# A change to a kernel

A Trainium2 kernel in raw Bass. Each change is traced through the code before it is run; then its result is given, and at the end why.

## The inputs

From the reference program:

~~~python
kernel_name = 'mk_macaron_d2_jaxref_r8_3e36d1'
~~~

The reference program's inputs, by name, type and shape:

~~~text
L0_attn_x: float32 [8, 256, 128]
L0_attn_Wqkv: float32 [384, 128]
L0_attn_Wout: float32 [128, 128]
L0_attn_bout: float32 [128]
L0_ffn_gate_w: float32 [128, 8]
L0_ffn_w1: float32 [8, 128, 512]
L0_ffn_w2: float32 [8, 512, 128]
L1_attn_W_q: float32 [128, 128]
L1_attn_b_q: float32 [128]
L1_attn_W_k: float32 [128, 128]
L1_attn_b_k: float32 [128]
L1_attn_W_v: float32 [128, 128]
L1_attn_b_v: float32 [128]
L1_attn_W_o: float32 [128, 128]
L1_attn_b_o: float32 [128]
L1_attn_rel_k_table: float32 [5, 8]
L1_attn_rel_v_table: float32 [5, 8]
L1_ffn_gate_W: float32 [8, 128]
L1_ffn_w1_e: float32 [8, 128, 512]
L1_ffn_w3_e: float32 [8, 128, 512]
L1_ffn_w2_e: float32 [8, 512, 128]
L1_ffn_w1_s: float32 [8, 128, 64]
L1_ffn_w3_s: float32 [8, 128, 64]
L1_ffn_w2_s: float32 [8, 64, 128]
~~~

## The kernel

This version passes the check below. Parts that the changes do not touch are left out, as marked.

~~~python
from contextlib import ExitStack
import numpy as np
import concourse.bass as bass
from concourse import mybir
FP32 = mybir.dt.float32
BF16 = mybir.dt.bfloat16
FP32R = mybir.dt.float32r
I32 = mybir.dt.int32
U32 = mybir.dt.uint32
ALU = mybir.AluOpType
ACT = mybir.ActivationFunctionType
AX = mybir.AxisListType
P = 128
B, S, D = 8, 256, 128
TPB = S // P
T = B * TPB
# ... lines 17 to 21 left out
GROUP = 4
TOP = 2
ROW = D + 2
BLOCKS = (T * P * TOP + E * (P - 1)) // P
FETCH = 3
FETCHES = BLOCKS // FETCH
SLOTS = 16
# ... lines 29 to 32 left out
H, HD = 16, 8
# ... lines 34 to 36 left out
class Net:
    def __init__(self, nc, ctx):
# ... lines 39 to 60 left out
        self.best = self.sb("best8", [B * E, 8])
# ... lines 62 to 65 left out
        self.xload = [self.sem(f"x_loaded_{g}") for g in range(T // GROUP)]
# ... lines 67 to 71 left out
        views, at = {}, 0
# ... lines 73 to 90 left out
class Landed:
    def __init__(self, net, name, many):
        self.sem, self.base = net.shared(name)
        net.counts[name] = self.base + 16 * many
    def at(self, n):
        return self.base + 16 * n
class Chain:
    def __init__(self, eng, sem, base=0):
        self.eng, self.sem, self.base, self.n = eng, sem, base, 0
    def __call__(self, ins):
        ins.then_inc(self.sem, 1)
        self.n += 1
        return self.base + self.n
    def then_wait(self, ins):
        self.eng.wait_ge(self.sem, self(ins))
class Tally:
    def __init__(self, net, name, per, turns=B):
        self.sem, self.base = net.shared(name)
        self.new = self.base == 0
        self.per = per
        net.counts[name] = self.base + turns * per
    def prime(self, eng):
        if self.new:
            eng.sem_inc(self.sem, 1)
    def at(self, n, k):
        return n * self.per + (self.base + k + 1)
class Spread:
    def __init__(self, net, name):
        self.net = net
        self.first = net.ready is None
        self.own = net.sem(f"{name}_stats_steps")
        self.var_ready = net.sem(f"{name}_var_ready")
        self.rstd_ready = net.sem(f"{name}_rstd_ready")
    def vector(self, dve, g):
        net, v = self.net, self.net.nc.vector
        tiles = range(g * GROUP, (g + 1) * GROUP)
        if self.first:
            dve.wait_ge(net.xload[g], 16)
        for t in tiles:
            ins = v.bn_stats(net.stats[:, t, :], net.x[:, t, :])
        ins.then_inc(self.own, 1)
        dve.wait_ge(self.own, 2 * g + 1)
        for t in tiles:
            ins = v.bn_aggr(net.mv[:, t, :], net.stats[:, t, :])
        ins.then_inc(self.own, 1)
        dve.wait_ge(self.own, 2 * g + 2)
        at = slice(g * GROUP, (g + 1) * GROUP)
        v.tensor_scalar_add(net.vareps[:, at], net.mv[:, at, 1], EPS).then_inc(self.var_ready, 1)
    def gpsimd(self, pool):
        net = self.net
        for g in range(T // GROUP):
            pool.wait_ge(self.var_ready, g + 1)
            at = slice(g * GROUP, (g + 1) * GROUP)
            net.nc.gpsimd.tensor_tensor(net.rstd[:, at], net.vareps[:, at], net.minus_half[:, at],
                                        ALU.pow).then_inc(self.rstd_ready, 1)
    def wait(self, dve, g):
        dve.wait_ge(self.rstd_ready, g + 1)
class Front:
    def __init__(self, net, name, gate_w, loaded, normed, split=False):
        self.net, self.gate_w, self.loaded, self.normed, self.split = net, gate_w, loaded, normed, split
        groups = T // GROUP
        self.spread = Spread(net, name)
        self.xn = Tally(net, "front_xn", groups, 1)
        self.xnT_psum = Tally(net, "front_xnT_psum", groups, 1)
        self.xnT = Tally(net, "front_xnT", groups, 1)
        self.logits = Tally(net, "front_logits", 1, 1)
        self.logit = Tally(net, "front_logit", 1, 1)
        self.exps = Tally(net, "front_exps", 1, 1)
        if split:
            self.lower = Tally(net, "front_lower", T // GROUP, 1)
    def vector(self, dve, chain, between=lambda g: None):
        net, v = self.net, self.net.nc.vector
        def lower(g):
            at = slice(g * GROUP * P, (g + 1) * GROUP * P)
            dve.wait_ge(self.xnT.sem, self.xnT.at(0, g + 1))
            v.tensor_tensor(net.xnT_lower[:, at], net.xnT[:, at], net.xnT_upper[:, at],
                            ALU.subtract).then_inc(self.lower.sem, 1)
        self.spread.vector(dve, 0)
        for g in range(T // GROUP):
            if (g + 1) * GROUP < T:
                self.spread.vector(dve, g + 1)
            self.spread.wait(dve, g)
            for t in range(g * GROUP, (g + 1) * GROUP):
                ins = normalise(net, self.normed[:, t, :], t)
            ins.then_inc(self.xn.sem, 1)
            between(g)
            if self.split and g:
                lower(g - 1)
        if self.split:
            lower(T // GROUP - 1)
        dve.wait_ge(self.logits.sem, self.logits.at(0, 1))
        lg = net.bank[7][:, 0:T * E].rearrange("p (t e) -> p t e", e=E)
        chain.then_wait(v.reduce_max(net.rmax[:, :], lg, AX.X))
        v.tensor_tensor(net.logit[:, :, :], lg, net.rmax[:, :].unsqueeze(2).to_broadcast([P, T, E]),
                        ALU.subtract).then_inc(self.logit.sem, 1)
# ... lines 186 to 188 left out
        chain.then_wait(v.tensor_tensor(net.prob[:, :, :], net.prob[:, :, :],
                                        net.rsum[:, :].unsqueeze(2).to_broadcast([P, T, E]), ALU.mult))
    def scalar(self, act, between=lambda g: None):
        net, nc = self.net, self.net.nc
        width = GROUP * P
        for g in range(T // GROUP):
# ... lines 195 to 203 left out
    def tensor(self, pe):
        net, nc = self.net, self.net.nc
        groups = T // GROUP
        for g in range(groups + 1):
            if g < groups:
                pe.wait_ge(self.xn.sem, self.xn.at(0, g + 1))
                for q in range(GROUP):
                    ins = nc.tensor.transpose(net.bank[g][:, q * P:(q + 1) * P],
                                              self.normed[:, g * GROUP + q, :], net.ident[:, :])
# ... lines 213 to 217 left out
            for t in range((g - 1) * GROUP, g * GROUP):
# ... lines 219 to 222 left out
    at = slice(t, t + 1) if isinstance(t, int) else bass.ds(t, 1)
    return net.nc.vector.tensor_scalar(dst, net.x[:, at, :].rearrange("p a d -> p (a d)"), net.mv[:, at, 0],
                                       net.rstd[:, at], ALU.subtract, ALU.mult)
class ExpertChoice:
    def __init__(self, net, name, gate_w, w1, w2, loaded):
        self.net, self.w1, self.w2 = net, w1, w2
        self.before = net.ready
# ... lines 230 to 238 left out
        pairs = B // 2
# ... lines 240 to 245 left out
        self.spread = Tally(net, "choice_spread", E, pairs)
# ... lines 247 to 253 left out
        net.ready = (self.added.sem, self.added.at(pairs, 0))
    def turns(self, eng, prepare, experts):
        prepare(0)
        for i in range(B // 2):
            experts(i, i + 1 < B // 2)
    def vector(self, dve):
        net, v = self.net, self.net.nc.vector
# ... lines 261 to 264 left out
        for t in (self.front.xn, self.front.logit, self.router_steps, self.picked, self.routed, self.prepared,
                  self.split_steps, self.selector,
                  self.spread, self.summed, self.added):
            t.prime(dve)
        chain = Chain(dve, self.router_steps.sem, self.router_steps.at(0, 0))
        self.front.vector(dve, chain)
        by_half = net.gate[:, :, :].rearrange("p t e -> p (t e)").rearrange("p (a n e) -> p n a e", a=TPB, n=B)
        chain.then_wait(v.tensor_copy(by_half, net.prob[:, :, :].rearrange("p (n a) e -> p n a e", a=TPB)))
        dve.wait_ge(self.probT_psum.sem, self.probT_psum.at(0, 1))
        chain.then_wait(v.tensor_copy(net.probT[:, :], net.bank[7][0:B * E, 256:512]))
# ... lines 275 to 286 left out
        for k, dst in enumerate((net.gate, net.pos)):
            src = net.bank[7][:, k * T * E:(k + 1) * T * E].rearrange("p (a n e) -> p n a e", a=TPB, n=B)
# ... lines 289 to 292 left out
        def prepare_tile(i, q):
# ... lines 294 to 297 left out
            step = 2 * q
            normalise(net, net.xnq[:, q, :], t).then_inc(self.split_steps.sem, 1)
            dve.wait_ge(self.split_steps.sem, self.split_steps.at(i, step + 1))
            v.tensor_copy(net.xnq_upper[:, q, :], net.xnq[:, q, :]).then_inc(self.split_steps.sem, 1)
            pos = net.pos[:, at, :].rearrange("p a e -> p (a e)")
            v.tensor_tensor(net.pick[:, q, :, :], pos.unsqueeze(2).to_broadcast([P, E, CAP]),
                            net.numbers[:, :].unsqueeze(1).to_broadcast([P, E, CAP]), ALU.is_equal)
            dve.wait_ge(self.split_steps.sem, self.split_steps.at(i, step + 2))
# ... lines 306 to 317 left out
        def spread(i, e):
            dve.wait_ge(self.bcast.sem, self.bcast.at(i, e + 1))
            dve.wait_ge(self.combined.sem, self.combined.at(i, max(e - 3, 0)))
            v.tensor_scalar(net.back[:, e % 4, :], net.bank[6 + e % 2][:, 0:S], net.number_col[:, :], None,
                            ALU.is_equal).then_inc(self.spread.sem, 1)
# ... lines 323 to 336 left out
        def experts(i, more):
            for e in range(E + 2):
                if e == E and more:
                    select(i + 1)
                if e < E:
                    spread(i, e)
# ... lines 343 to 353 left out
    def gpsimd(self, pool):
        self.front.spread.gpsimd(pool)
    def scalar(self, act):
        net, nc = self.net, self.net.nc
        for t in (self.front.xnT, self.front.exps, self.xgT, self.hidden, self.ycopied):
            t.prime(act)
# ... lines 360 to 383 left out
    def tensor(self, pe):
        net, nc, mm = self.net, self.net.nc, self.net.nc.tensor.matmul
        if not self.before:
            pe.wait_ge(net.const, 4)
        for t in (self.front.xnT_psum, self.front.logits, self.probT_psum, self.turned, self.gathered, self.bcast,
                  self.up, self.down, self.combined):
            t.prime(pe)
# ... lines 391 to 393 left out
        for tt in range(TPB):
            ins = nc.tensor.transpose(net.bank[7][0:B * E, 256 + tt * P:256 + (tt + 1) * P],
                                      pr[:, tt * B * E:(tt + 1) * B * E], net.ident[:, :])
        ins.then_inc(self.probT_psum.sem, 1)
        pe.wait_ge(self.picked.sem, self.picked.at(0, 1))
        for k, src in enumerate((net.gateT, net.posT)):
            for tt in range(TPB):
                ins = nc.tensor.transpose(net.bank[7][:, (k * TPB + tt) * B * E:(k * TPB + tt + 1) * B * E],
                                          src[:, tt * P:(tt + 1) * P], net.ident[0:B * E, 0:B * E])
# ... lines 403 to 405 left out
        def gather(i):
            pe.wait_ge(self.spread.sem, self.spread.at(i, 0))
# ... lines 408 to 415 left out
        def broadcast(i, e):
# ... lines 417 to 419 left out
            pe.wait_ge(self.spread.sem, self.spread.at(i, max(e - 1, 0)))
# ... lines 421 to 435 left out
        def combine(i, e):
            pe.wait_ge(self.ycopied.sem, self.ycopied.at(i, e + 1))
            pe.wait_ge(self.spread.sem, self.spread.at(i, e + 1))
# ... lines 439 to 457 left out
def choice_buffers(net):
    rows, pairs = B * E, B // 2
# ... lines 460 to 463 left out
    net.shared_upper = net.late_rounded[:, net.choice_at + CHOICE_WORDS - 2 * F:]
    net.rowsels = v["row_selectors"].rearrange("r (i m) -> r i m", i=pairs)
    net.rowsel, net.posTb, net.posT = v["row_selector"], v["pick_number_T_bf16"], v["pick_number_T"]
    net.probT, net.leftT, net.gateT = v["prob_T"], v["left_T"], v["gate_T"]
    net.pos = v["pick_number"].rearrange("p (t e) -> p t e", e=E)
    net.y = v["pick_results"].rearrange("p (a d) -> p a d", a=2)
    net.xnq = net.prod2[:, :, :, :].rearrange("p a b d -> p (a b) d")
    net.pick = net.xnT_upper.rearrange("p (q e k) -> p q e k", q=4, e=E)
    parts = net.xnT_lower[:, 0:2 * 4 * D].rearrange("p (i q d) -> p i q d", i=2, q=4)
    net.xnq_upper, net.xnq_lower = parts[:, 0], parts[:, 1]
    third = net.choice_at // 3
    net.back = net.late[:, third:2 * third].rearrange("p (a k) -> p a k", a=4)
    net.xgT = net.late[:, 2 * third:3 * third].rearrange("p (e b k) -> p e b k", e=E, b=2)
    net.numbers = net.sb("numbers_row", [P, CAP])
    net.number_col = net.sb("numbers_column", [P, 1])
    net.choice_steps = net.sem("choice_constants_steps")
    net.choice_const = net.sem("choice_constants_ready")
def choice_constants(net, pool):
# ... lines 482 to 491 left out
    for i in range(B // 2):
        part = view[:, i * E:(i + 1) * E, :, :]
        ins = g.affine_select(out=part, in_=part, compare_op=ALU.is_equal, fill=0.0, base=-2 * E * i,
# ... lines 495 to 499 left out
    at = BLOCKS * ROW
    net.rows = v["block_rows"][:, 0:T * TOP * ROW].rearrange("p (t k w) -> p t k w", t=T, k=TOP)
    net.back_rows = v["block_rows"][:, 0:T * TOP * D].rearrange("p (t k d) -> p t k d", t=T, k=TOP)
    net.block_rows = v["block_rows"].rearrange("p (b w) -> p b w", b=BLOCKS)
    net.block_T = net.late_rounded[:, at:at + 4 * P].rearrange("p (i s k) -> p i s k", i=2, s=2)
    net.results = net.xnT[:, 0:SLOTS * D].rearrange("p (s d) -> p s d", s=SLOTS)
    net.hidden = net.hid[:, 0].rearrange("p (s f) k -> p s (f k)", s=2)
    net.hiddenT = net.hid[:, 1].rearrange("p (s f) k -> p s f k", s=2)
    net.place = net.sb("row_places", [P, T, TOP], U32)
    net.chosen = net.sb("chosen_bf16", [P, T, E], BF16)
    net.blocks = net.sb("blocks_by_expert", [P, E])
    net.block_end = net.sb("block_ends", [P, E])
    net.expert_of = net.sb("expert_of_block", [1, BLOCKS], I32)
    net.before_it = net.sb("tokens_before", [P, P], BF16)
    net.every = net.sb("tokens_all", [P, P], BF16)
    net.resume = net.sb("scan_resume", [P, E, T])
    net.block_sizes = net.sb("block_sizes", [P, T])
    net.block_numbers = net.sb("block_numbers", [1, BLOCKS])
    net.empty_row = net.sb("empty_row", [P, ROW])
    net.token_steps = net.sem("token_constants_steps")
    net.token_const = net.sem("token_constants_ready")
# ... lines 521 to 534 left out
class TokenChoice:
    def __init__(self, net, name, gate_w, whole, lower, upper, loaded):
        self.net, self.loaded = net, loaded
        (self.w1, self.w3, self.w2), self.lower = whole, lower
        self.uppers = upper
        self.before = net.ready
# ... lines 541 to 557 left out
        self.numbered = Tally(net, "tokens_rows_numbered", 1 + T // GROUP, 1)
# ... lines 559 to 568 left out
        slots = [len(range(s, BLOCKS, SLOTS)) for s in range(SLOTS)]
        self.sent = Landed(net, "rows_sent", T * TOP)
        self.fetched = [Landed(net, f"blocks_fetched_{n}", 1) for n in range(FETCHES)]
        self.returned = [Landed(net, f"block_returned_{s}", slots[s]) for s in range(SLOTS)]
        self.back = [Landed(net, f"results_back_{g}", 1) for g in range(T // GROUP)]
        self.added = Tally(net, "tokens_added", 2 * (T // GROUP), 1)
        net.ready = (self.added.sem, self.added.at(1, 0))
    def share(self, who, g):
        groups = T // GROUP
        if who == "scalar":
            return range(g * 2 * NE // groups, (g + 1) * 2 * NE // groups)
        last = 2 * NE - BY_POOL
        return range(g * last // groups, (g + 1) * last // groups)
# ... lines 582 to 589 left out
    def sync_first(self, sp):
        sp.wait_ge(self.net.token_const, 1)
        rows = self.sorted_rows.rearrange("(b p) w -> p b w", p=P)
        sp.dma_start(rows, self.net.empty_row[:, :].unsqueeze(1).to_broadcast([P, BLOCKS, ROW])
                     ).then_inc(self.emptied, 16)
    def sync(self, sp):
        net = self.net
# ... lines 597 to 604 left out
        for g, landed in enumerate(self.back):
            at = slice(g * GROUP, (g + 1) * GROUP)
            sp.dma_start(net.back_rows[:, at, :, :].rearrange("p t k d -> p t (k d)"), results[:, at, :]
                         ).then_inc(landed.sem, 16)
    def vector(self, dve):
        net, v = self.net, self.net.nc.vector
# ... lines 611 to 614 left out
        for t in (self.front.xn, self.front.lower, self.front.logit, self.router_steps, self.selected, self.placed,
                  self.experts, self.gated, self.out, self.rows_lower, self.added):
            t.prime(dve)
# ... lines 618 to 658 left out
        groups = T // GROUP
        for g in range(groups):
            at = slice(g * GROUP, (g + 1) * GROUP)
# ... lines 662 to 666 left out
        self.add_back(dve, groups - 1, 2 * groups - 1)
    def add_back(self, dve, g, steps):
        net, at = self.net, slice(g * GROUP, (g + 1) * GROUP)
# ... lines 670 to 673 left out
    def token_choice(self, dve, chain):
        net, v = self.net, self.net.nc.vector
# ... lines 676 to 696 left out
        chain(v.tensor_tensor(by_expert[2], by_expert[1][:, :, T - 1:T].to_broadcast([P, E, T]),
                              net.block_sizes[:, :].unsqueeze(1).to_broadcast([P, E, T]), ALU.is_gt))
# ... lines 699 to 703 left out
        chain.then_wait(v.scalar_tensor_tensor(by_expert[0], net.blocks[:, :].unsqueeze(2).to_broadcast([P, E, T]),
# ... lines 705 to 713 left out
        chain.then_wait(v.tensor_tensor(by_tile[2], by_tile[1], later[:, :].unsqueeze(2).to_broadcast([P, T, E]),
# ... lines 715 to 719 left out
        after = net.v[0:1, :, :, :].rearrange("p a b d -> p (a b d)")[:, 0:BLOCKS * E].rearrange("p (n e) -> p n e", e=E)
        chain.then_wait(v.tensor_tensor(after, net.block_numbers[:, :].unsqueeze(2).to_broadcast([1, BLOCKS, E]),
                                        net.block_end[0:1, :].unsqueeze(1).to_broadcast([1, BLOCKS, E]), ALU.is_ge))
# ... lines 723 to 726 left out
    def gpsimd(self, pool):
        net, g = self.net, self.net.nc.gpsimd
        self.numbered.prime(pool)
        self.front.spread.gpsimd(pool)
        g.iota(net.rows[:, :, :, D:D + 1].bitcast(I32).rearrange("p t k w -> p t (k w)"), [[TOP * P, T], [1, TOP]],
               base=0, channel_multiplier=TOP).then_inc(self.numbered.sem, 1)
        for n in range(T // GROUP):
            at = slice(n * GROUP, (n + 1) * GROUP)
            pool.wait_ge(self.front.xn.sem, self.front.xn.at(0, n + 1))
            g.tensor_copy(net.rows[:, at, 1, 0:D], net.rows[:, at, 0, 0:D]).then_inc(self.numbered.sem, 1)
        if self.splits:
            for k in range(2 * NE - BY_POOL, 2 * NE):
                self.lower_weight(pool, net.nc.gpsimd, k)
        pool.wait_ge(self.emptied, 16)
        pool.wait_ge(self.numbered.sem, self.numbered.at(1, 0))
        pool.wait_ge(self.placed.sem, self.placed.at(0, 1))
        for t in range(T):
            for k in range(TOP):
                g.indirect_dma_start(self.sorted_rows, bass.IndirectOffsetOnAxis(ap=net.place[:, t, k:k + 1], axis=0),
                                     net.rows[:, t, k, :], None).then_inc(self.sent.sem, 16)
        for b in range(BLOCKS):
            slot = b % SLOTS
            pool.wait_ge(self.out.sem, self.out.at(0, self.first_block + b + 1))
            where = net.block_rows[:, b, D:D + 1].bitcast(U32)
            g.indirect_dma_start(self.result_rows, bass.IndirectOffsetOnAxis(ap=where, axis=0),
                                 net.results[:, slot, :], None, bounds_check=T * P * TOP - 1,
                                 oob_is_err=False).then_inc(self.returned[slot].sem, 16)
    def scalar(self, act):
        net, nc = self.net, self.net.nc
        for t in (self.front.xnT, self.front.exps, self.act, self.hidT, self.rows_upper):
            t.prime(act)
        if self.splits:
            self.weights_upper.prime(act)
# ... lines 760 to 790 left out
    def tensor(self, pe):
        net, nc, mm = self.net, self.net.nc, self.net.nc.tensor.matmul
        if not self.before:
            pe.wait_ge(net.const, 4)
        for t in (self.front.xnT_psum, self.front.logits, self.counted, self.up, self.turned, self.down, self.rowsT):
            t.prime(pe)
        self.front.tensor(pe)
        pe.wait_ge(self.front.lower.sem, self.front.lower.at(0, T // GROUP))
# ... lines 799 to 815 left out
        def up(i):
            kind, n = self.units[i]
            pe.wait_ge(self.gated.sem, self.gated.at(0, max(i - 1, 0)))
            if kind == "shared":
                high, low = (part[:, n * P:(n + 1) * P] for part in (net.xnT_upper, net.xnT_lower))
# ... lines 821 to 848 left out
            pe.wait_ge(self.hidT.sem, self.hidT.at(0, i + 1))
            pe.wait_ge(self.out.sem, self.out.at(0, max(i - 1, 0)))
            for f in range(FT):
                if kind == "shared":
                    w2 = self.w2[:, E, f, :]
                else:
                    w2 = self.w2[:, :, :, :].rearrange("p e f d -> p (e f d)")[:, bass.ds(expert[i] + f * D, D)]
                ins = mm(net.bank[5 + i % 2][:, 0:D], net.hiddenT[:, i % 2, f, :], w2, start=(f == 0),
                         stop=(f == FT - 1))
            ins.then_inc(self.down.sem, 1)
        up(0)
        count()
        for i in range(len(self.units) + 1):
            if i + 1 < len(self.units):
                up(i + 1)
            ahead = i + 2 - self.first_block
            if 0 <= ahead < BLOCKS:
                read_expert(ahead)
                turn_rows(ahead)
            if i >= 1:
                down(i - 1)
            if i < len(self.units):
                turn_hidden(i)
VS = 32
ST = 64
MASKED = slice(51, 58)
SPLIT_Q = ((0, 3), (3, 2), (5, 1))
SPLIT_K = ((0, 0, 2, 3), (0, 5, 1, 1), (1, 1, 2, 3), (2, 2, 1, 1))
SCALE = float(HD) ** -0.5
class Attention:
    def __init__(self, net, name, rel, w):
        self.net, self.name, self.rel, self.w = net, name, rel, w
        self.before = net.ready
        self.pairs = ((0, 0), (1, 0), (1, 1)) if rel else ((0, 0), (1, 1))
        self.units = [(qt, kt, u) for qt, kt in self.pairs for u in range(2)]
        nu = len(self.units)
        self.units_first = sum(1 for qt, _, _ in self.units if qt == 0)
        self.spread = Spread(net, name)
        self.xn = Tally(net, "attn_xn", 1)
        self.xnT_psum = Tally(net, "attn_xnT_psum", 1)
        self.xnT = Tally(net, "attn_xnT", 1)
# ... lines 890 to 896 stand in the diff
        self.a_scored = Tally(net, "attn_a_scored", nu)
        self.amax = Tally(net, "attn_amax", nu)
        self.mparts = Tally(net, "attn_mparts", 1)
        self.qTb = Tally(net, "attn_qTb", 2)
        self.b_scored = Tally(net, "attn_b_scored", nu)
        self.exps = Tally(net, "attn_exps", nu)
        self.pv = Tally(net, "attn_pv", nu)
        self.special = Tally(net, "attn_special", 1)
        self.pspecial = Tally(net, "attn_pspecial", 1)
        self.attended = Tally(net, "attn_attended", 2)
        self.oT_psum = Tally(net, "attn_oT_psum", 1)
        self.oT = Tally(net, "attn_oT", 1)
        self.y = Tally(net, "attn_y", 1)
        self.added = Tally(net, "attn_added", 1)
        self.biased = Tally(net, "attn_biased", 1)
        self.front_steps = Tally(net, "attn_front_steps", 13 if rel else 6)
        self.max_steps = Tally(net, "attn_max_steps", 8 if rel else 6)
        self.back_steps = Tally(net, "attn_back_steps", 9 if rel else 5)
        self.vready = Tally(net, "attn_vready", 1)
        self.pvT = Tally(net, "attn_pvT", 2)
        self.pv_tokens = Tally(net, "attn_pv_tokens", 2)
        net.ready = (self.added.sem, self.added.at(B, 0))
    def permute(self, copy, dst, src, back=False):
        if self.rel:
            return copy(dst[:, 0:S], src[:, 0:S])
        for tt in range(TPB):
            runs = ((slice(tt * P, tt * P + 120), slice(tt * 120, tt * 120 + 120)),
                    (slice(tt * P + 120, tt * P + 128), slice(240 + tt, 255 + tt, 2)))
            for patched, natural in runs:
                to, fro = (natural, patched) if back else (patched, natural)
                ins = copy(dst[:, to], src[:, fro])
        return ins
    def turns(self, eng, first, step):
        first()
        for n in range(B):
            step(n, n % 2, n + 1 < B, n + 2 < B)
    def vector(self, dve):
        net, v = self.net, self.net.nc.vector
        if self.before:
            dve.wait_ge(*self.before)
        for t in (self.xn, self.proj_read, self.parts, self.stacks, self.amax, self.mparts, self.special, self.attended,
                  self.added, self.vready, self.front_steps, self.max_steps, self.back_steps):
            t.prime(dve)
        self.spread.vector(dve, 0)
        if self.rel:
            v.memset(net.qs[:, :, :, :, MASKED].rearrange("p b t h s -> p (b t h) s"), 0.0)
        self.spread.wait(dve, 0)
        def normalise(n):
            dve.wait_ge(self.xnT_psum.sem, self.xnT_psum.at(n, 0))
            for tt in range(TPB):
                t = n * TPB + tt
                at = slice(t, t + 1) if isinstance(t, int) else bass.ds(t, 1)
                ins = v.tensor_scalar(net.xn[:, tt, :], net.x[:, at, :].rearrange("p a d -> p (a d)"),
                                      net.mv[:, at, 0], net.rstd[:, at], ALU.subtract, ALU.mult)
            ins.then_inc(self.xn.sem, 1)
        def project(n, b, tt, chain):
            dve.wait_ge(self.proj.sem, self.proj.at(n, tt + 1))
            main, shifted = net.bank[4], net.bank[5]
            if self.rel:
                chain(v.tensor_tensor(net.qk[:, tt, :], main[:, 0:2 * D], net.add_far[:, 0:2 * D], ALU.add))
                chain(v.tensor_tensor(net.v[:, b, tt, :], main[:, 2 * D:3 * D], net.add_far[:, 2 * D:3 * D], ALU.add))
                chain(v.tensor_tensor(net.kv2[:, b, tt, 0, :], main[:, D:3 * D], net.add_self[:, :], ALU.add))
                v.tensor_tensor(net.kv2[:, b, tt, 1, :], shifted[:, 0:2 * D], net.add_prev[:, :],
                                ALU.add).then_inc(self.proj_read.sem, 1)
            else:
                chain(v.tensor_copy(net.qk[:, tt, :], main[:, 0:2 * D]))
                v.tensor_copy(net.v[:, b, tt, :], main[:, 2 * D:3 * D]).then_inc(self.proj_read.sem, 1)
        def split(n, b, chain, between=lambda: None, then=lambda: None):
            dve.wait_ge(self.proj_read.sem, self.proj_read.at(n, 2))
            chain.then_wait(v.tensor_copy(net.part[:, 0], net.qk[:, :, :]))
            chain.then_wait(v.tensor_tensor(net.rest[:, :, :], net.qk[:, :, :], net.part[:, 0], ALU.subtract))
            between()
            chain.then_wait(v.tensor_copy(net.part[:, 1], net.rest[:, :, :]))
            chain.then_wait(v.tensor_tensor(net.rest[:, :, :], net.rest[:, :, :], net.part[:, 1], ALU.subtract))
            v.tensor_copy(net.part[:, 2], net.rest[:, :, :]).then_inc(self.parts.sem, 1)
            then()
            dve.wait_ge(self.parts.sem, self.parts.at(n, 1))
            v.memset(net.qs[:, b, :, :, 48:51], 0.0)
            for tt in range(TPB):
# ... lines 976 to 988 stand in the diff
            sp = net.sp[:, b]
            for tt in range(TPB):
                ins = v.tensor_tensor(net.prod[:, tt, :, :], net.kv2[:, b, tt, :, 0:D],
                                      net.qk[:, tt, 0:D].unsqueeze(1).to_broadcast([P, 2, D]), ALU.mult)
            chain.then_wait(ins)
            chain.then_wait(v.reduce_sum(
                sp.rearrange("p a b h -> p (a b h)"),
                net.prod[:, :, :, :].rearrange("p a b (h d) -> p (a b h) d", d=HD), AX.X))
            chain.then_wait(v.tensor_scalar(sp[:, 0, 1, :], sp[:, 0, 1, :], net.first_row[:, :], None, ALU.add))
        def special_values(n, b, chain):
            sp = net.sp[:, b]
            dve.wait_ge(self.pspecial.sem, self.pspecial.at(n, 1))
            if self.rel:
                for tt in range(TPB):
                    v2 = net.kv2[:, b, tt, :, D:2 * D].rearrange("p b (h d) -> p b h d", d=HD)
                    ins = v.tensor_tensor(net.prod2[:, tt, :, :].rearrange("p b (h d) -> p b h d", d=HD), v2,
                                          sp[:, tt, :, :].unsqueeze(3).to_broadcast([P, 2, H, HD]), ALU.mult)
                chain.then_wait(ins)
                chain.then_wait(v.tensor_tensor(net.prod2[:, :, 0, :], net.prod2[:, :, 0, :], net.prod2[:, :, 1, :],
                                                ALU.add))
                chain.then_wait(v.tensor_tensor(net.spsum[:, :, :], sp[:, :, 0, :], sp[:, :, 1, :], ALU.add))
            else:
                chain.then_wait(v.tensor_scalar(net.spsum[:, :, :], sp[:, :, 0, :], 12.0, None, ALU.mult))
        def largest(n, a):
            qt, kt, u = self.units[a]
            dve.wait_ge(self.a_scored.sem, self.a_scored.at(n, a + 1))
            out = net.mx[:, int(kt != qt), qt, :].rearrange("p (j r) -> p r j", r=2)[:, :, 4 * u:4 * u + 4]
            v.reduce_max(out, net.scores[:, 0].rearrange("p r (j k) -> p r j k", j=4), AX.X).then_inc(self.amax.sem, 1)
        def maximum(n, b, chain):
            dve.wait_ge(self.amax.sem, self.amax.at(n, len(self.units)))
            m = net.mx[:, 0, :, :]
            sp = net.sp[:, b]
            if self.rel:
                chain.then_wait(v.tensor_tensor(m, m, sp[:, :, 0, :], ALU.max))
                chain.then_wait(v.tensor_tensor(m, m, sp[:, :, 1, :], ALU.max))
                chain.then_wait(v.tensor_tensor(net.mx[:, 0, 1, :], net.mx[:, 0, 1, :], net.mx[:, 1, 1, :], ALU.max))
            else:
                chain.then_wait(v.tensor_scalar(m, m, net.short_row[:, :], None, ALU.max))
            chain.then_wait(v.tensor_scalar(net.mneg[:, :, :], m, -1.0, None, ALU.mult))
            mrow = [net.qs[:, b, :, :, 48 + i] for i in range(3)]
            chain.then_wait(v.tensor_copy(mrow[0], net.mneg[:, :, :]))
# ... lines 1030 to 1033 left out
            if self.rel:
                ins = v.tensor_tensor(sp, sp, net.mneg[:, :, :].unsqueeze(2).to_broadcast([P, TPB, 2, H]), ALU.add)
# ... lines 1036 to 1038 left out
        def finish(n, qt, chain):
# ... lines 1040 to 1042 left out
            chain.then_wait(v.tensor_tensor(den, pv[:, :, HD], net.spsum[:, qt, :], ALU.add))
            chain.then_wait(v.reciprocal(den, den))
            o = net.att[:, qt, :].rearrange("p (h d) -> p h d", d=HD)
            src = pv[:, :, 0:HD]
            if self.rel:
                chain.then_wait(v.tensor_tensor(o, src, net.prod2[:, qt, 0, :].rearrange("p (h d) -> p h d", d=HD),
                                                ALU.add))
                src = o
            v.tensor_tensor(o, src, den.unsqueeze(2).to_broadcast([P, H, HD]),
# ... lines 1052 to 1059 left out
        def values(n, b):
            if isinstance(n, int) and n == 0:
                ins = v.tensor_copy(net.vaug[:, :, :, 0:HD],
                                    net.v[:, b].rearrange("p t (h d) -> p t h d", d=HD))
            else:
                dve.wait_ge(self.pv.sem, self.pv.at(n, 0))
                ins = v.tensor_copy(net.vaug[:, :, :, 0:HD],
                                    net.v[:, b].rearrange("p t (h d) -> p t h d", d=HD))
# ... lines 1068 to 1070 left out
        def first():
# ... lines 1072 to 1080 left out
            for g in range(1, T // GROUP):
                self.spread.vector(dve, g)
            self.spread.wait(dve, T // GROUP - 1)
            project_and_maximise(0, 0)
            values(0, 0)
        def project_and_maximise(n, b, with_max=True, with_front=True, then=lambda: None, late=lambda: None):
            most = len(self.units)
            if with_front:
                front = chain_of(self.front_steps, n + 1)
            maxima = iter(range(most))
            def some(many):
                for _ in range(many if with_max else 0):
                    largest(n, next(maxima))
            some(1)
            late()
            if with_front:
                project(n + 1, 1 - b, 0, front)
            some(1)
            if with_front:
                project(n + 1, 1 - b, 1, front)
                split(n + 1, 1 - b, front, lambda: some(1), lambda: some(int(most > 4)))
                some(1)
                special_scores(n + 1, 1 - b, front)
                assert front.n == self.front_steps.per, front.n
            for a in maxima if with_max else ():
                largest(n, a)
            then()
            if with_max:
                longest = chain_of(self.max_steps, n)
                maximum(n, b, longest)
                assert longest.n == self.max_steps.per, longest.n
        def step(n, b, with_max, with_front):
            back = chain_of(self.back_steps, n)
            if with_front:
                normalise(n + 2)
            special_values(n, b, back)
            late = (lambda: None) if isinstance(n, int) and n == 0 else (lambda: add(n - 1))
            project_and_maximise(n + 1, 1 - b, with_max, with_front, lambda: finish(n, 0, back), late)
            if with_max:
                values(n + 1, 1 - b)
            finish(n, 1, back)
            assert back.n == self.back_steps.per, back.n
            if not with_max:
                add(n)
        self.turns(dve, first, step)
# ... lines 1126 to 1134 stand in the diff
                            ALU.add).then_inc(self.biased.sem, 1)
    def scalar(self, act):
        net, nc = self.net, self.net.nc
        for t in (self.xnT, self.qkT, self.qTb, self.exps, self.pspecial, self.pvT, self.oT):
            t.prime(act)
        def normed(n):
            act.wait_ge(self.xnT_psum.sem, self.xnT_psum.at(n, 1))
            self.permute(nc.scalar.copy, net.xnTb[:, 1:1 + S], net.bank[4][:, 0:S]).then_inc(self.xnT.sem, 1)
        def stacked(n, b, groups):
            for g in groups:
                dst = (net.qT[:, 0], net.kT[:, b, 0], net.qT[:, 1], net.kT[:, b, 1])[g]
                act.wait_ge(self.stackT.sem, self.stackT.at(n, g + 1))
                nc.scalar.copy(dst.rearrange("p j t -> p (j t)"), net.bankb[4 + g % 2]).then_inc(self.qkT.sem, 1)
        def shifted_queries(n):
            for tt in range(TPB):
                act.wait_ge(self.stackTm.sem, self.stackTm.at(n, tt + 1))
                nc.scalar.copy(net.qTm[:, tt].rearrange("p j t -> p (j t)"), net.bankb[6 + tt]
                               ).then_inc(self.qTb.sem, 1)
        def special(n, b):
            act.wait_ge(self.special.sem, self.special.at(n, 1))
            sp = net.sp[:, b] if self.rel else net.sp[:, b, :, 0, :]
            nc.scalar.activation(sp, sp, ACT.Exp).then_inc(self.pspecial.sem, 1)
        def exponentials(n):
            for i in range(len(self.units)):
                act.wait_ge(self.b_scored.sem, self.b_scored.at(n, i + 1))
                act.wait_ge(self.pv.sem, self.pv.at(n, max(i - 1, 0)))
                nc.scalar.activation(net.pT[:, i % 2, :, :], net.scores[:, 1], ACT.Exp).then_inc(self.exps.sem, 1)
                if i == self.units_first:
                    by_head(n, 0)
            by_head(n, 1)
        def by_head(n, qt):
            act.wait_ge(self.pv.sem, self.pv.at(n, (self.units_first, len(self.units))[qt]))
            nc.scalar.copy(net.pvT[:, qt, :], net.bank[6 + qt]).then_inc(self.pvT.sem, 1)
        def turned(n):
            act.wait_ge(self.oT_psum.sem, self.oT_psum.at(n, 1))
            self.permute(nc.scalar.copy, net.oT[:, :], net.bank[5][:, S:2 * S], back=True).then_inc(self.oT.sem, 1)
        def first():
            for n in range(2):
                normed(n)
                stacked(n, n, range(4))
        def step(n, b, with_max, with_front):
# ... lines 1176 to 1186 left out
        self.turns(act, first, step)
    def tensor(self, pe):
        net, nc, mm = self.net, self.net.nc, self.net.nc.tensor.matmul
        w = self.w
        nu = len(self.units)
        pe.wait_ge(net.att_const, 1)
        pe.wait_ge(*w["loaded"])
        for t in (self.xnT_psum, self.proj, self.stackT, self.stackTm, self.a_scored, self.b_scored, self.pv,
                  self.pv_tokens, self.oT_psum, self.y):
            t.prime(pe)
        def score(slot, left, right, u, mask):
            for r in range(2 if mask else 0):
                bank = net.scores[:, slot, r, :]
                cols, m = mask
                out = bank.rearrange("p (j k) -> p j k", j=4)[:, :, cols]
                mm(out, net.identb[:, :], m.unsqueeze(1).to_broadcast([P, 4, m.shape[1]]), start=True, stop=False,
                   skip_group_check=True)
            for jj in range(4):
                for r in range(2):
                    rows = slice(64 * r, 64 * r + 64)
                    ins = mm(net.scores[:, slot, r, jj * P:(jj + 1) * P], left[rows, 4 * u + jj, :],
                             right[rows, 4 * u + jj, :], start=not mask, stop=(not mask or jj == 3),
                             skip_group_check=True)
            return ins
        def turn_normed(n):
            pe.wait_ge(self.xn.sem, self.xn.at(n, 1))
            pe.wait_ge(self.qkT.sem, self.qkT.at(n, 0))
            for tt in range(TPB):
                ins = nc.tensor.transpose(net.bank[4][:, tt * P:(tt + 1) * P], net.xn[:, tt, :], net.ident[:, :])
            ins.then_inc(self.xnT_psum.sem, 1)
        def project(n, tt):
            pe.wait_ge(self.xnT.sem, self.xnT.at(n, 1))
            pe.wait_ge(self.proj_read.sem, self.proj_read.at(n, tt))
            ins = mm(net.bank[4][:, 0:3 * D], net.xnTb[:, 1 + tt * P:1 + (tt + 1) * P], w["qkv"],
                     start=True, stop=True)
            if self.rel:
                if tt == 0 and not (isinstance(n, int) and n < 3):
                    pe.wait_ge(self.added.sem, self.added.at(n - 3, 1))
                ins = mm(net.bank[5][:, 0:2 * D], net.xnTb[:, tt * P:(tt + 1) * P], w["qkv"][:, D:3 * D],
                         start=True, stop=True)
            ins.then_inc(self.proj.sem, 1)
        def turn_stack(src, bank):
            for j in range(H // 2):
                ins = nc.tensor.transpose(bank[:, j * P:(j + 1) * P],
                                          src[:, 2 * j:2 * j + 2, :].rearrange("p h s -> p (h s)"), net.identb[:, :])
# ... lines 1232 to 1239 stand in the diff
                if g >= 2:
                    pe.wait_ge(self.qkT.sem, self.qkT.at(n, g - 1))
                src = (net.qs[:, b, 0], net.ks[:, 0], net.qs[:, b, 1], net.ks[:, 1])[g]
                turn_stack(src, net.bankb[4 + g % 2]).then_inc(self.stackT.sem, 1)
        def query_scores(n, b, a):
            qt, kt, u = self.units[a]
            if a == 0:
                pe.wait_ge(self.qkT.sem, self.qkT.at(n, 4))
            pe.wait_ge(self.amax.sem, self.amax.at(n, a))
            score(0, net.qT[:, qt], net.kT[:, b, kt], u, w["mask"][kt == qt]).then_inc(self.a_scored.sem, 1)
        def key_scores(n, b, i):
            qt, kt, u = self.units[i]
            if i == 0:
                pe.wait_ge(self.qTb.sem, self.qTb.at(n, 2))
            pe.wait_ge(self.exps.sem, self.exps.at(n, i))
            score(1, net.kT[:, b, kt], net.qTm[:, qt], u, w["maskT"][kt == qt]).then_inc(self.b_scored.sem, 1)
        def shifted_queries(n, b):
            pe.wait_ge(self.mparts.sem, self.mparts.at(n, 1))
            pe.wait_ge(self.attended.sem, self.attended.at(n, 0))
            for tt in range(TPB):
                turn_stack(net.qs[:, b, tt], net.bankb[6 + tt]).then_inc(self.stackTm.sem, 1)
        def values(n, b, i):
            qt, kt, u = self.units[i]
            if i == 0:
                pe.wait_ge(self.vready.sem, self.vready.at(n, 1))
            pe.wait_ge(self.exps.sem, self.exps.at(n, i + 1))
            first = i == 0 or self.units[i - 1][0] != qt
            for jj in range(4):
                for r in range(2):
                    h = 2 * (4 * u + jj) + r
                    rows, cols = slice(32 * (h % 4), 32 * (h % 4) + VS), slice(h // 4 * P, (h // 4 + 1) * P)
                    ins = mm(net.bank[6 + qt][rows, cols], net.vaug[:, kt, h, :],
                             net.pT[:, i % 2, r, jj * P:(jj + 1) * P], start=(first and jj < 2),
                             stop=(kt == qt and u == 1 and jj >= 2), skip_group_check=True)
            ins.then_inc(self.pv.sem, 1)
        def by_token(n, qt):
            pe.wait_ge(self.pvT.sem, self.pvT.at(n, qt + 1))
            for c in range(H // 4):
                ins = nc.tensor.transpose(net.bank[6 + qt][:, c * P:(c + 1) * P], net.pvT[:, qt, c * P:(c + 1) * P],
                                          net.ident[:, :])
            ins.then_inc(self.pv_tokens.sem, 1)
        def turn_attended(n):
            pe.wait_ge(self.attended.sem, self.attended.at(n, 2))
            if not (isinstance(n, int) and n + 2 >= B):
# ... lines 1284 to 1294 left out
        def first():
# ... lines 1296 to 1298 left out
            stacks(0, 0, range(4))
# ... lines 1300 to 1304 left out
            stacks(1, 1, range(4))
            shifted_queries(0, 0)
        def step(n, b, with_max, with_front):
# ... lines 1308 to 1328 left out
            if with_front:
                stacks(n + 2, b, (0, 1))
            by_token(n, 1)
            if with_front:
                stacks(n + 2, b, (2, 3))
# ... lines 1334 to 1338 left out
        self.turns(pe, first, step)
def attention_buffers(net):
    sb = net.sb
    net.xnTb = sb("normed_T_batch", [P, 1 + S])
# ... lines 1343 to 1345 left out
    net.qk = v["q_k"].rearrange("p (t c) -> p t c", t=TPB)
    net.part = v["bf16_parts"].rearrange("p (i t c) -> p i t c", i=3, t=TPB)
    net.rest = v["split_rest"].rearrange("p (t c) -> p t c", t=TPB)
    net.prod = v["special_products"].rearrange("p (t a d) -> p t a d", t=TPB, a=2)
    net.xnT_lower = lower[:, 0:T * P]
    net.vaug = sb("v_and_one", [P, TPB, H, VS])
    net.pvT = net.hid[:, 1].rearrange("p a b -> p (a b)").rearrange("p (a b) -> p a b", a=2)
    net.v = sb("v_tokens", [P, 2, TPB, D])
    net.prod2 = sb("special_values", [P, TPB, 2, D])
    net.spsum = sb("special_sum", [P, TPB, H])
    net.kv2, upper = net.sb_twice("kv_self_and_previous", [P, 2, TPB, 2, 2 * D])
    net.xnT_upper = upper[:, :, :, :, :].rearrange("p a b c d -> p (a b c d)")
    net.sp = sb("special_scores", [P, 2, TPB, 2, H])
    net.mx = sb("score_max", [P, 2, TPB, H])
    net.mneg = sb("minus_max", [P, TPB, H])
    net.mrest = sb("minus_max_rest", [P, TPB, H])
    net.qs = sb("q_stack", [P, 2, TPB, H, ST], BF16)
    net.ks = sb("k_stack", [P, TPB, H, ST], BF16)
    net.qT = net.hid[:, 0].rearrange("p a b -> p (a b)").bitcast(BF16).rearrange("p (t u k) -> p t u k", t=TPB, k=P)
    stacks = TPB * (H // 2) * P // 2
    net.late, net.late_rounded = net.sb_twice("stacks_and_choice", [P, 3 * stacks + CHOICE_WORDS])
    net.qTm = net.late[:, 0:stacks].bitcast(BF16).rearrange("p (t u k) -> p t u k", t=TPB, k=P)
    net.kT = net.late[:, stacks:3 * stacks].bitcast(BF16).rearrange("p (b t u k) -> p b t u k", b=2, t=TPB, k=P)
    net.choice_at = 3 * stacks
    net.pT = net.xnT[:, :].rearrange("p (a b k) -> p a b k", a=2, b=2)
    net.den = sb("softmax_sum", [P, TPB, H])
    net.att = sb("attended_tokens", [P, TPB, D])
    net.oT = sb("attended_T", [P, S])
    net.add_far = sb("add_far", [P, 3 * D])
    net.add_self = sb("add_self", [P, 2 * D])
    net.add_prev = sb("add_prev", [P, 2 * D])
    net.first_row = sb("first_row_mask", [P, 1])
    net.short_row = sb("short_patch_rows", [P, 1])
    net.causal = sb("causal_masks", [P, 4, P], BF16)
    net.member = sb("patch_members", [7, P])
    net.bias = sb("biases_everywhere", [P, 3 * D])
    net.table = sb("rel_tables_everywhere", [P, 2, 3, HD])
    net.patchsum = net.sem("patch_members_multiplied")
    net.made = net.sem("attention_constants_steps")
    net.att_const = net.sem("attention_constants_ready")
    net.biases = net.sem("biases_loaded")
def attention_constants(net, block_gpsimd):
    g, pool = net.nc.gpsimd, block_gpsimd
    chain = Chain(pool, net.made)
    for t, value in ((net.xnTb[:, 0:1], 0.0), (net.vaug[:, :, :, :], 0.0),
                     (net.qs[:, :, :, :, :].rearrange("p b t h s -> p (b t h s)"), 0.0),
                     (net.ks[:, :, :, :], 0.0), (net.first_row[:, :], 0.0),
                     (net.short_row[:, :], 0.0), (net.causal[:, :, :], 0.0), (net.member[:, :], 1.0)):
        ins = g.memset(t, value)
    chain.then_wait(ins)
    g.memset(net.ks[:, :, :, 48:51], 1.0)
    g.memset(net.vaug[:, :, :, HD], 1.0)
# ... lines 1398 to 1412 left out
    for kv in range(2):
        b = net.bias[:, (1 + kv) * D:(2 + kv) * D].rearrange("p (h d) -> p h d", d=HD)
        for row, dst in ((0, far[:, (1 + kv) * D:(2 + kv) * D]), (1, net.add_prev[:, kv * D:(kv + 1) * D]),
                         (2, net.add_self[:, kv * D:(kv + 1) * D])):
            ins = g.tensor_tensor(dst.rearrange("p (h d) -> p h d", d=HD), b,
                                  net.table[:, kv, row, :].unsqueeze(1).to_broadcast([P, H, HD]), ALU.add)
    for q in (net.wqkv0[:, 0:D], net.wqkv1[:, 0:D]):
        ins = g.tensor_scalar(q, q, SCALE, None, ALU.mult)
    chain.then_wait(ins)
def attention_mask(net, dve):
# ... lines 1423 to 1426 left out
    for tt in range(TPB):
        v.tensor_copy(net.ks[:, tt, :, MASKED], patches.unsqueeze(1).to_broadcast([P, H, 7]))
        for b in range(2):
            ins = v.tensor_scalar(net.qs[:, b, tt, :, MASKED], patches.unsqueeze(1).to_broadcast([P, H, 7]), -1.0,
# ... lines 1431 to 1435 left out
def build(nc, x, l0_qkv, l0_out, l0_bout, l1_q, l1_k, l1_v, l1_bq, l1_bk, l1_bv, l1_out, l1_bout, rel_k, rel_v,
          l0_gate, l0_w1, l0_w2, l1_gate, l1_w1, l1_w3, l1_w2, l1_s1, l1_s3, l1_s2, out, stages=range(6)):
    with ExitStack() as ctx:
        net = Net(nc, ctx)
# ... lines 1440 to 1448 left out
        net.gates_loaded = (net.sem("router_weights_loaded"), 2 * 16)
        stored = net.sem("stored")
        net.wqkv0 = net.sb("l0_wqkv", [P, 3 * D])
        net.wqkv1 = net.sb("l1_wqkv", [P, 3 * D])
# ... lines 1453 to 1482 left out
        def _(sp):
            for g, loaded in enumerate(net.xload):
                at = slice(g * GROUP, (g + 1) * GROUP)
# ... lines 1486 to 1495 left out
            for i, b in enumerate((l1_bq, l1_bk, l1_bv)):
                sp.dma_start(net.bias[:, i * D:(i + 1) * D], row(b).to_broadcast([P, D])).then_inc(net.biases, 16)
            for i, t in enumerate((rel_k, rel_v)):
                sp.dma_start(net.table[:, i, :, :].rearrange("p r d -> p (r d)"),
                             row(t.rearrange("r d -> (r d)")[0:3 * HD]).to_broadcast([P, 3 * HD])
# ... lines 1501 to 1503 left out
            sp.dma_start(l0_bias[:, :], row(l0_bout).to_broadcast([P, D])).then_inc(att_loaded, 16)
            sp.dma_start(l1_bias[:, :], row(l1_bout).to_broadcast([P, D])).then_inc(att_loaded, 16)
# ... lines 1506 to 1556 left out
def kernel(**inputs):
# ... lines 1558 to 1566 left out
    out = nc.dram_tensor("out_x", (B, S, D), FP32, kind="ExternalOutput").ap()
# ... lines 1568 to 1570 left out
~~~

## The check

Each version is built for the chip and then run in the instruction-level simulator with its race detector on. The run must end, and the outputs must be finite and agree with the reference within bounds. A version can fail by a data race, a semaphore race, a deadlock, NaN or inf, wrong values, a read of memory that it has not written, or a refusal by the build. The simulator fills memory that was never written with NaN and refuses most reads of bytes that still belong to an earlier tile. The race detector takes semaphore waits and drains, with what follows from them, as order. Queue order serves between TensorE's matmuls and transposes, except in the row-tile case below; on another engine it does not order a compute instruction's write after an earlier compute instruction's read, whatever the distance. It also counts as data races, when nothing orders them, two engines on one PSUM bank and 32-partition quadrant, reads included; two matmuls from different row tiles of one tiling mode into one bank and quadrant; and two Pool instructions in which different Q7 cores both read or both write the same 16 partitions, the cores being counted from each operand's start partition. A wait on an engine's compute instruction covers its earlier compute instructions. Most reads of SBUF or PSUM bytes last written under another tensor's name are refused, padding included.

## Change 1, to the kernel above

~~~diff
--- before.py
+++ after.py
@@ -890,7 +890,8 @@
         self.proj = Tally(net, "attn_proj", 2)
         self.proj_read = Tally(net, "attn_proj_read", 2)
         self.parts = Tally(net, "attn_parts", 1)
-        self.stacks = Tally(net, "attn_stacks", 1)
+        self.stacks = Tally(net, "attn_stacks", 2)
+        self.key_stacks = Tally(net, "attn_key_stacks", 2)
         self.stackT = Tally(net, "attn_stackT", 4)
         self.stackTm = Tally(net, "attn_stackTm", 2)
         self.qkT = Tally(net, "attn_qkT", 4)
@@ -976,13 +977,12 @@
                 slots = net.qs[:, b, tt, :, 0:48].rearrange("p h (s d) -> p h s d", d=HD)
                 for i, (first, many) in enumerate(SPLIT_Q):
                     q = net.part[:, i, tt, 0:D].rearrange("p (h d) -> p h d", d=HD).unsqueeze(2)
-                    v.tensor_copy(slots[:, :, first:first + many, :], q.to_broadcast([P, H, many, HD]))
-                slots = net.ks[:, tt, :, 0:48].rearrange("p h (s d) -> p h s d", d=HD)
-                for i, first, many, step in SPLIT_K:
-                    k = net.part[:, i, tt, D:2 * D].rearrange("p (h d) -> p h d", d=HD).unsqueeze(2)
-                    ins = v.tensor_copy(slots[:, :, first:first + (many - 1) * step + 1:step, :],
-                                        k.to_broadcast([P, H, many, HD]))
+                    ins = v.tensor_copy(slots[:, :, first:first + many, :], q.to_broadcast([P, H, many, HD]))
+                if tt == 0:
+                    ins.then_inc(self.stacks.sem, 1)
             ins.then_inc(self.stacks.sem, 1)
+            if n + 1 < B:
+                dve.wait_ge(self.key_stacks.sem, self.key_stacks.at(n, 2))
         def special_scores(n, b, chain):
             if not self.rel:
                 return
@@ -1126,9 +1126,20 @@
     def gpsimd(self, pool):
         net, g = self.net, self.net.nc.gpsimd
         self.biased.prime(pool)
+        self.key_stacks.prime(pool)
         self.spread.gpsimd(pool)
         pool.wait_ge(*self.w["loaded"])
         for n in range(B):
+            pool.wait_ge(self.parts.sem, self.parts.at(n, 1))
+            for tt in range(TPB):
+                if n:
+                    pool.wait_ge(self.stackT.sem, self.stackT.at(n - 1, 2 * tt + 2))
+                slots = net.ks[:, tt, :, 0:48].rearrange("p h (s d) -> p h s d", d=HD)
+                for i, first, many, step in SPLIT_K:
+                    k = net.part[:, i, tt, D:2 * D].rearrange("p (h d) -> p h d", d=HD).unsqueeze(2)
+                    ins = g.tensor_copy(slots[:, :, first:first + (many - 1) * step + 1:step, :],
+                                        k.to_broadcast([P, H, many, HD]))
+                ins.then_inc(self.key_stacks.sem, 1)
             xt = net.x[:, n * TPB:(n + 1) * TPB, :]
             pool.wait_ge(self.xn.sem, self.xn.at(n, 1))
             g.tensor_tensor(xt, xt, self.w["bias"].unsqueeze(1).to_broadcast([P, TPB, D]),
@@ -1232,8 +1243,11 @@
             return ins
         def stacks(n, b, groups):
             for g in groups:
+                if g % 2:
+                    pe.wait_ge(self.key_stacks.sem, self.key_stacks.at(n, g // 2 + 1))
+                else:
+                    pe.wait_ge(self.stacks.sem, self.stacks.at(n, g // 2 + 1))
                 if g == 0:
-                    pe.wait_ge(self.stacks.sem, self.stacks.at(n, 1))
                     pe.wait_ge(self.proj_read.sem, self.proj_read.at(n, 2))
                 if g == 1 and not (isinstance(n, int) and n < 3):
                     pe.wait_ge(self.added.sem, self.added.at(n - 3, 1))
~~~

### Trace

1. The diff, hunk by hunk.
 - Tallies: `attn_stacks` goes from 1 to 2 per turn; a new tally `attn_key_stacks` has 2 per turn.
 - DVE `split`: the copies into `net.ks` leave. The query copies into `net.qs` increment `stacks` after tt 0 and again after tt 1. A wait `key_stacks.at(n, 2)` is added while `n + 1 < B`.
 - Pool `gpsimd`: it primes `key_stacks`. Per turn it waits on `parts` and, for n > 0, on `stackT`, copies `net.part` into `net.ks`, and increments `key_stacks` after each tt. This sits ahead of the bias add.
 - PE `stacks`: even g waits on `stacks`, odd g on `key_stacks`.

2. Counts of the two tallies. `at(n, k)` is `n * per + base + k + 1`, and `prime` supplies the 1.
 - For `stacks`, per 2: turn 0 reaches base+2 after tt 0 and base+3 after tt 1. `if tt == 0: ins.then_inc(...)` gives the first. The final `ins.then_inc(self.stacks.sem, 1)` gives the second, on tt 1's last copy, because `ins` was rebound. PE at g=0 waits `at(n, 1)`, and at g=2 waits `at(n, 2)`. For n=7 these are base+16 and base+17, and the total is 16 plus the prime.
 - For `key_stacks`: g=1 waits `at(n, 1)` and g=3 waits `at(n, 2)`, which match tt 0 and tt 1.
 - Both counts agree. DVE primes `stacks` through its existing list and Pool primes the new tally.

3. Legality of the Pool copies. `g.tensor_copy` reads `net.part` in SBUF (a view of `bf16_parts`) and writes `net.ks` in SBUF, both BF16, with no PSUM operand. The Trainium skill's GPSIMD page lists `tensor_copy` among the engine's memory operations and forbids only PSUM. The target has partition, head, slot and d dimensions, with slot steps of 3, 1, 2 and 1 from `SPLIT_K`; its shape is the one that DVE used. The source is a broadcast of the same shape. Nothing here refuses the build.

4. Are the bytes that Pool reads ready, and are the old `ks` bytes free?
 - `part` 0, 1 and 2 are written by DVE. The last write increments `parts`, and the earlier ones go through `chain.then_wait`. Pool waits `self.parts.at(n, 1)`, so the reads follow all three writes.
 - `ks[:, 0]` is read by PE's g=1 transposes and `ks[:, 1]` by g=3. `turn_stack(...).then_inc(self.stackT.sem, 1)` counts once per g, so `at(n - 1, 2)` covers g=1 and `at(n - 1, 4)` covers g=3. Pool waits `2 * tt + 2`, that is 2 and 4.
 - For turn 0, Pool's own constants come first: `net.ks` is memset with a `chain.then_wait`, and columns 48:51 are set to 1.0. The new copies touch columns 0:48 only, and DVE's `MASKED` write is 51:58.

 These orders hold.

5. Is `net.part` safe from the next `split`? The new DVE wait `key_stacks.at(n, 2)` stands at the end of `split(n)`, so `split(n + 1)` overwrites `part` only after Pool has read it. For n=7 the wait is skipped and no later `split` follows in this stage. Pool's increment of `biased` for turn 7 is issued after the turn's key copies, and PE waits on `key_stacks` before its transposes. No race is visible here.

6. Does the new DVE wait close a cycle with Pool? Before it reaches its loop, Pool runs
 `self.spread.gpsimd(pool)` and then `pool.wait_ge(*self.w["loaded"])`.
 `Spread.gpsimd` is `for g in range(T // GROUP): pool.wait_ge(self.var_ready, g + 1)` followed by one `pow` per group. T is B * TPB = 8 * 2 = 16 and GROUP is 4, so there are four groups. Pool passes this call only once `var_ready` has reached 4.

7. Who raises `var_ready`? Only `Spread.vector` on DVE, once per call, by `.then_inc(self.var_ready, 1)`. In `Attention.vector` the first call is `self.spread.vector(dve, 0)`, giving 1. DVE then runs `self.spread.wait(dve, 0)`, which Pool satisfies after its g=0 trip. Pool moves on to g=1 and waits for `var_ready >= 2`.
 The remaining calls are in `first()`: `for g in range(1, T // GROUP): self.spread.vector(dve, g)`, followed by `self.spread.wait(dve, T // GROUP - 1)`, `project_and_maximise(0, 0)` and `values(0, 0)`.

8. Where does `split(0, ...)` stand? The opening lines of `first()` are left out, so its place has to be fixed from the printed ones.
 - `project_and_maximise(0, 0)` calls `split(n + 1, ...)`, that is `split(1)`. In `step(n)` the call is `project_and_maximise(n + 1, ...)`, so its front part serves turns 2 and up. Turn 0's split therefore stands in neither.
 - `project_and_maximise(0, 0)` begins with `some(1)`, that is `largest(0, 0)`, which waits `a_scored.at(0, 1)`.
 - PE raises that in `query_scores`, after `qkT.at(0, 4)`. That needs all four stack transposes of turn 0, and so the `stacks` increments of `split(0)`.

 So `split(0)` must run before `project_and_maximise(0, 0)`. The printed lines between the group loop and that call are only `self.spread.wait(...)`, so `split(0)` lies in the opening lines, ahead of the loop for g = 1 to 3.

9. Could the omitted opening raise `var_ready` further itself? A second call for group 1 would add two more to `own` beyond what the printed loop's `2 * g + 1` and `2 * g + 2` count, and the printed loop already covers groups 1 to 3 exactly once. After `self.spread.vector(dve, 0)`, `var_ready` stays at 1 until that loop.

10. Run of turn 0.
 - DVE: `split(0)` writes `part`, increments `parts`, copies the queries, and increments `stacks` twice. Since 0 + 1 < 8, it then waits for `key_stacks >= base + 3`.
 - Pool: it has primed `key_stacks` to base+1, done g=0 of the spread, and waits for `var_ready >= 2`. Its key copies for turn 0 come after three more such waits.
 - DVE would raise `var_ready` to 2 in the loop after `split(0)`, but it stands in that wait.

 Neither can move: DVE waits for Pool's key copies, and Pool waits for DVE's group-1 variance. `loaded` and PE play no part. Both queues run in program order, so no schedule avoids it, and the first attention stage that runs meets it at turn 0.

11. Did the old code have this edge? DVE wrote the keys itself and, in this stage up to `split(0)`, waited on Pool only for `rstd_ready` of groups already submitted. The first `biased` work came after the spread, so Pool could wait on groups 1 to 3 while DVE went on through `split(0)`. The hang comes only from the new wait.

12. Remaining place: the PE waits. In `stacks(0, 0, range(4))`, g=0 passes on the query increment, and g=1 waits for `key_stacks >= base + 2`, which Pool never raises. PE stops too, as a consequence of the same cycle.

13. Weighing. Counts, operand legality and the ordering of `ks` and `part` hold. The certain fault is the wait at the end of `split(0)` against Pool's four-group spread, met in the first turn and before any output. The forecast is a deadlock.

Verdict before the run: it deadlocks (chance of passing: 3 in 100).

### Result

The version deadlocked.

~~~text
DeadlockException: Deadlock detected!
simulate(): machine quiescent with 36 timeline(s) still parked — deadlock:
  core 0 I-1633: parked on SemWait { wait: SyncWait { sync_type: semaphore, id: 156, ant_name: Some("attn_key_stacks"), wait_mode: sem_ge_imm, wait_value: Some(3), wait_reg: None }, receive_overhead_ns: 11 }
  core 0 I-239: parked on SemWait { wait: SyncWait { sync_type: semaphore, id: 147, ant_name: Some("attn_1_var_ready"), wait_mode: sem_ge_imm, wait_value: Some(2), wait_reg: None }, receive_overhead_ns: 35 }
  core 0 I-5163: parked on SemWait { wait: SyncWait { sync_type: semaphore, id: 157, ant_name: Some("attn_stackT"), wait_mode: sem_ge_imm, wait_value: Some(3), wait_reg: None }, receive_overhead_ns: 8 }
[cut]
~~~

## Trying a fix

Steps 6 to 10 found this fault. The parked wait on attn_key_stacks for 3 is at(0, 2) with base 0; that on attn_1_var_ready for 2 is Pool at g = 1. The repair must guard net.part where split(n) rewrites it, after DVE's group loop.

~~~diff
--- before.py
+++ after.py
@@ -965,4 +965,6 @@
         def split(n, b, chain, between=lambda: None, then=lambda: None):
             dve.wait_ge(self.proj_read.sem, self.proj_read.at(n, 2))
+            if n:
+                dve.wait_ge(self.key_stacks.sem, self.key_stacks.at(n - 1, 2))
             chain.then_wait(v.tensor_copy(net.part[:, 0], net.qk[:, :, :]))
             chain.then_wait(v.tensor_tensor(net.rest[:, :, :], net.qk[:, :, :], net.part[:, 0], ALU.subtract))
@@ -982,6 +984,4 @@
                     ins.then_inc(self.stacks.sem, 1)
             ins.then_inc(self.stacks.sem, 1)
-            if n + 1 < B:
-                dve.wait_ge(self.key_stacks.sem, self.key_stacks.at(n, 2))
         def special_scores(n, b, chain):
             if not self.rel:
~~~

split(0) no longer waits, so DVE reaches groups 1 to 3 and Pool leaves its spread. split(1) then waits for turn 0's key copies, before the first write to net.part; later turns need only parts and stackT of turns already issued. No count changes. The hand-over of net.part to the next stage likely rests on biased in the left-out add. A second fault behind the first, in left-out lines, is the main risk. Chance of passing: 87 in 100.

The patched version passed the check.

The pass confirms that no deadlock or race remains in the simulator; the patched version was not run on a chip. The patch cures the fault and gives up no part of the change. "must guard" is false: `turn_normed(n)` waits `qkT.at(n, 0)`, which already follows Pool's reads. "need only" is false: Pool also passes `xn` of earlier turns. The hand-over through `biased` was a guess at left-out lines.

## Why change 1 failed

The rule comes from the code: each queue meets its waits in order, so a wait for Pool also waits for all the waits that stand ahead of Pool's increment. The Trainium skill's page on debugging hangs names unsatisfiable semaphore waits as a cause of hangs, so a chip would hang too.

Before the change DVE made the key copies itself. The rewrite of `net.part` was ordered behind them through `stacks`, `stackT`, `qkT`, `xnT_psum`, `xnT` and `proj`. With `key_stacks` ahead of the odd transposes, that chain covers Pool's reads as well.

The trace in hindsight. The forecast before the run was right, and steps 6 to 10 decided it. Step 3 is false in "slot steps of 3, 1, 2 and 1": `SPLIT_K` gives 3, 1, 3 and 1, without effect on the verdict. Step 8 inferred the place of `split(0)`, which stands in left-out lines, from the printed ones; the two parks on `attn_key_stacks` and `var_ready` bear it out. Step 12's stop of PE is supported indirectly, by the `attn_stackT` park. The pass of the patched version agrees with step 11, that the new wait brought the hang.

To carry over. When work moves to another engine and a wait for it is added, list everything that engine must finish first in its own program order, and check that none of it needs an increment that the waiting engine issues only after the new wait.
